# Attribute-holder class in the allocator and in build, and the name of the batch-norm parameter tile in ffn1

A Trainium2 kernel in raw Bass, reviewed for correctness before it was run.

## The reference

~~~python
import numpy as np
import jax
import jax.numpy as jnp
def _softmax(x, axis=-1):
    return jax.nn.softmax(x, axis=axis)
def _gelu(x):
    return jax.nn.gelu(x, approximate=True)
def _silu(x):
    return jax.nn.silu(x)
def _sigmoid(x):
    return jax.nn.sigmoid(x)
def _layernorm(x, axis=-1, eps=1e-05):
    m = jnp.mean(x, axis=axis, keepdims=True)
    v = jnp.var(x, axis=axis, keepdims=True)
    return (x - m) / jnp.sqrt(v + eps)
def _scatter_add(tgt, idx, src, axis=0):
    return tgt.at[idx].add(src)
def _segment_sum(src, seg, n):
    return jax.ops.segment_sum(src, seg, n)
kernel_name = 'mk_gnn_ffn_d2_gnn_r8_1d7e40'
def setup_inputs(seed: int=0):
    np.random.seed(seed)
    _w = jnp.asarray
    def _rec_inputs():
        import jax
        import jax.numpy as jnp
        _gk = jax.random.key(seed)
        x = -0.0003713 + 1 * jax.random.normal(jax.random.fold_in(_gk, 1), (6250, 256), jnp.float32)
        _s = jax.random.randint(jax.random.fold_in(_gk, 2), (100000,), 0, 6250, jnp.int32)
        _d = jax.random.randint(jax.random.fold_in(_gk, 3), (100000,), 0, 6250, jnp.int32)
        _loop = jnp.arange(6250, dtype=jnp.int32)
        src = jnp.concatenate([_s, _d, _loop])
        dst = jnp.concatenate([_d, _s, _loop])
        _o = jnp.argsort(dst, stable=True)
        src = src[_o]
        dst = dst[_o]
        edge_type_8 = jax.random.randint(jax.random.fold_in(_gk, 13), (206250,), 0, 8, jnp.int32)
        edge_weight = jax.random.uniform(jax.random.fold_in(_gk, 14), (206250,), jnp.float32, 0.0, 1)
        return (x, src, dst, edge_type_8, edge_weight)
    x, src, dst, edge_type_8, edge_weight = _rec_inputs()
    def _L0_gnn_setup():
        import jax, jax.numpy as jnp
        import numpy as np
        N_NODES = 6250
        N_EDGES = 100000
        IN_FEAT = 256
        OUT_FEAT = 256
        NUM_RELS = 8
        NUM_BASES = 8
        SUBMAT_IN = IN_FEAT // NUM_BASES
        SUBMAT_OUT = OUT_FEAT // NUM_BASES
        key = jax.random.key(seed)
        k_h, k_w, k_src, k_dst, k_rel, k_norm = jax.random.split(key, 6)
        h = jax.random.normal(k_h, (N_NODES, IN_FEAT), dtype=jnp.float32)
        weight = jax.random.normal(k_w, (NUM_RELS, NUM_BASES * SUBMAT_IN * SUBMAT_OUT), dtype=jnp.float32) * 0.05
        edge_src = jax.random.randint(k_src, (N_EDGES,), 0, N_NODES, dtype=jnp.int32)
        edge_dst = jax.random.randint(k_dst, (N_EDGES,), 0, N_NODES, dtype=jnp.int32)
        edge_rel = jax.random.randint(k_rel, (N_EDGES,), 0, NUM_RELS, dtype=jnp.int32)
        edge_norm = jax.random.uniform(k_norm, (N_EDGES,), dtype=jnp.float32)
        return {'h': h, 'weight': weight, 'edge_src': edge_src, 'edge_dst': edge_dst, 'edge_rel': edge_rel, 'edge_norm': edge_norm}
    _L0_gnn_all = _L0_gnn_setup()
    _L0_gnn_in = {k: v for k, v in _L0_gnn_all.items() if k in ('weight',)}
    del _L0_gnn_all
    def _L0_ffn_setup():
        import math
        import jax, jax.numpy as jnp
        import numpy as np
        CAPACITY_FACTOR = 1.25
        TOP_K = 2
        LN_EPS = 1e-05
        def _layer_norm(x, gamma, beta):
            mu = jnp.mean(x, axis=-1, keepdims=True)
            var = jnp.var(x, axis=-1, keepdims=True)
            return (x - mu) * jax.lax.rsqrt(var + LN_EPS) * gamma + beta
        key = jax.random.key(seed)
        ks = jax.random.split(key, 4)
        B, S, D, F, E = (8, 512, 256, 512, 8)
        x = jax.random.normal(ks[0], (B, S, D), dtype=jnp.float32)
        Wr = jax.random.normal(ks[1], (D, E), dtype=jnp.float32) / np.sqrt(D)
        br = jnp.zeros((E,), jnp.float32)
        W1 = jax.random.normal(ks[2], (E, D, F), dtype=jnp.float32) / np.sqrt(D)
        b1 = jnp.zeros((E, F), jnp.float32)
        W2 = jax.random.normal(ks[3], (E, F, D), dtype=jnp.float32) / np.sqrt(F)
        b2 = jnp.zeros((E, D), jnp.float32)
        gamma = jnp.ones((D,), jnp.float32)
        beta = jnp.zeros((D,), jnp.float32)
        return {'x': x, 'Wr': Wr, 'br': br, 'W1': W1, 'b1': b1, 'W2': W2, 'b2': b2, 'gamma': gamma, 'beta': beta}
    _L0_ffn_all = _L0_ffn_setup()
    _L0_ffn_in = {k: v for k, v in _L0_ffn_all.items() if k in ('Wr', 'br', 'W1', 'b1', 'W2', 'b2', 'gamma', 'beta')}
    del _L0_ffn_all
    def _L1_gnn_setup():
        import jax, jax.numpy as jnp
        import numpy as np
        N = 6250
        E = 100000
        IN_C = 256
        HEADS = 8
        OUT_C = 32
        key = jax.random.key(seed)
        k1, k2, k3, k4, k5 = jax.random.split(key, 5)
        x = jax.random.normal(k1, (N, IN_C), dtype=jnp.float32)
        edge_index = jax.random.randint(k2, (2, E), 0, N, dtype=jnp.int64)
        lim_W = float(np.sqrt(6.0 / (IN_C + HEADS * OUT_C)))
        lim_a = float(np.sqrt(6.0 / (HEADS + OUT_C)))
        W = jax.random.uniform(k3, (IN_C, HEADS * OUT_C), minval=-lim_W, maxval=lim_W, dtype=jnp.float32)
        a_src = jax.random.uniform(k4, (HEADS, OUT_C), minval=-lim_a, maxval=lim_a, dtype=jnp.float32)
        a_dst = jax.random.uniform(k5, (HEADS, OUT_C), minval=-lim_a, maxval=lim_a, dtype=jnp.float32)
        return {'x': x, 'edge_index': edge_index, 'W': W, 'a_src': a_src, 'a_dst': a_dst}
    _L1_gnn_all = _L1_gnn_setup()
    _L1_gnn_in = {k: v for k, v in _L1_gnn_all.items() if k in ('W', 'a_src', 'a_dst')}
    del _L1_gnn_all
    def _L1_ffn_setup():
        import jax, jax.numpy as jnp
        import numpy as np
        BN_EPS = 0.001
        def _bn(h, g, b, m, v):
            return g * (h - m) * jax.lax.rsqrt(v + BN_EPS) + b
        key = jax.random.key(seed)
        ks = jax.random.split(key, 8)
        B, F, Df = (256, 64, 256)
        E, H, D = (8, 256, 256)
        s1 = 1.0 / np.sqrt(Df)
        s2 = 1.0 / np.sqrt(H)
        return {'x': jax.random.normal(ks[0], (B, F, Df), jnp.float32), 'Wr': jax.random.normal(ks[1], (Df, E), jnp.float32) * s1, 'br': jnp.zeros((E,), jnp.float32), 'W1': jax.random.normal(ks[2], (E, Df, H), jnp.float32) * s1, 'b1': jnp.zeros((E, H), jnp.float32), 'g1': jnp.ones((E, H), jnp.float32), 'be1': jnp.zeros((E, H), jnp.float32), 'm1': jnp.zeros((E, H), jnp.float32), 'v1': jnp.ones((E, H), jnp.float32), 'W2': jax.random.normal(ks[3], (E, H, H), jnp.float32) * s2, 'b2': jnp.zeros((E, H), jnp.float32), 'g2': jnp.ones((E, H), jnp.float32), 'be2': jnp.zeros((E, H), jnp.float32), 'm2': jnp.zeros((E, H), jnp.float32), 'v2': jnp.ones((E, H), jnp.float32), 'Wo': jax.random.normal(ks[4], (E, H, D), jnp.float32) * s2, 'bo': jnp.zeros((E, D), jnp.float32)}
    _L1_ffn_all = _L1_ffn_setup()
    _L1_ffn_in = {k: v for k, v in _L1_ffn_all.items() if k in ('Wr', 'br', 'W1', 'b1', 'g1', 'be1', 'm1', 'v1', 'W2', 'b2', 'g2', 'be2', 'm2', 'v2', 'Wo', 'bo')}
    del _L1_ffn_all
    return {'x': x, 'src': src, 'dst': dst, 'edge_type_8': edge_type_8, 'edge_weight': edge_weight, 'L0_gnn_weight': _L0_gnn_in['weight'], 'L0_ffn_Wr': _L0_ffn_in['Wr'], 'L0_ffn_br': _L0_ffn_in['br'], 'L0_ffn_W1': _L0_ffn_in['W1'], 'L0_ffn_b1': _L0_ffn_in['b1'], 'L0_ffn_W2': _L0_ffn_in['W2'], 'L0_ffn_b2': _L0_ffn_in['b2'], 'L0_ffn_gamma': _L0_ffn_in['gamma'], 'L0_ffn_beta': _L0_ffn_in['beta'], 'L1_gnn_W': _L1_gnn_in['W'], 'L1_gnn_a_src': _L1_gnn_in['a_src'], 'L1_gnn_a_dst': _L1_gnn_in['a_dst'], 'L1_ffn_Wr': _L1_ffn_in['Wr'], 'L1_ffn_br': _L1_ffn_in['br'], 'L1_ffn_W1': _L1_ffn_in['W1'], 'L1_ffn_b1': _L1_ffn_in['b1'], 'L1_ffn_g1': _L1_ffn_in['g1'], 'L1_ffn_be1': _L1_ffn_in['be1'], 'L1_ffn_m1': _L1_ffn_in['m1'], 'L1_ffn_v1': _L1_ffn_in['v1'], 'L1_ffn_W2': _L1_ffn_in['W2'], 'L1_ffn_b2': _L1_ffn_in['b2'], 'L1_ffn_g2': _L1_ffn_in['g2'], 'L1_ffn_be2': _L1_ffn_in['be2'], 'L1_ffn_m2': _L1_ffn_in['m2'], 'L1_ffn_v2': _L1_ffn_in['v2'], 'L1_ffn_Wo': _L1_ffn_in['Wo'], 'L1_ffn_bo': _L1_ffn_in['bo']}
def reference(x, src, dst, edge_type_8, edge_weight, L0_gnn_weight, L0_ffn_Wr, L0_ffn_br, L0_ffn_W1, L0_ffn_b1, L0_ffn_W2, L0_ffn_b2, L0_ffn_gamma, L0_ffn_beta, L1_gnn_W, L1_gnn_a_src, L1_gnn_a_dst, L1_ffn_Wr, L1_ffn_br, L1_ffn_W1, L1_ffn_b1, L1_ffn_g1, L1_ffn_be1, L1_ffn_m1, L1_ffn_v1, L1_ffn_W2, L1_ffn_b2, L1_ffn_g2, L1_ffn_be2, L1_ffn_m2, L1_ffn_v2, L1_ffn_Wo, L1_ffn_bo):
    import jax
    import jax.numpy as jnp
    def _L0_gnn_ref(h, weight, edge_src, edge_dst, edge_rel, edge_norm):
        import jax, jax.numpy as jnp
        import numpy as np
        N_NODES = 6250
        N_EDGES = 100000
        IN_FEAT = 256
        OUT_FEAT = 256
        NUM_RELS = 8
        NUM_BASES = 8
        SUBMAT_IN = IN_FEAT // NUM_BASES
        SUBMAT_OUT = OUT_FEAT // NUM_BASES
        N, in_feat = h.shape
        R = weight.shape[0]
        msg = h[edge_src] * edge_norm[:, None]
        seg = edge_rel * N + edge_dst
        agg = jax.ops.segment_sum(msg, seg, num_segments=R * N)
        agg = agg.reshape(R, N, NUM_BASES, SUBMAT_IN)
        W = weight.reshape(R, NUM_BASES, SUBMAT_IN, SUBMAT_OUT)
        out = jnp.einsum('rnbi,rbio->nbo', agg, W)
        return out.reshape(N, NUM_BASES * SUBMAT_OUT)
    def _L0_ffn_ref(x, Wr, br, W1, b1, W2, b2, gamma, beta):
        import math
        import jax, jax.numpy as jnp
        import numpy as np
        CAPACITY_FACTOR = 1.25
        TOP_K = 2
        LN_EPS = 1e-05
        def _layer_norm(x, gamma, beta):
            mu = jnp.mean(x, axis=-1, keepdims=True)
            var = jnp.var(x, axis=-1, keepdims=True)
            return (x - mu) * jax.lax.rsqrt(var + LN_EPS) * gamma + beta
        B, S, D = x.shape
        E = Wr.shape[1]
        N = B * S
        K = TOP_K
        logits = jnp.mean(x, axis=1) @ Wr + br
        routing_weights = jax.nn.softmax(logits, axis=-1)
        capacity = float(math.ceil(N * CAPACITY_FACTOR / E))
        expected_loads = routing_weights.sum(axis=0) * (N / B)
        scale = jnp.where(expected_loads > capacity, capacity / expected_loads, 1.0)
        routing_weights = jax.nn.softmax(routing_weights * scale, axis=-1)
        rw_tok = jnp.broadcast_to(routing_weights[:, None, :], (B, S, E)).reshape(N, E)
        top_w, top_i = jax.lax.top_k(rw_tok, K)
        top_w = jax.nn.softmax(top_w, axis=-1)
        xf = x.reshape(N, D)
        h = jax.nn.gelu(jnp.einsum('nd,edf->enf', xf, W1) + b1[:, None, :], approximate=False)
        y = jnp.einsum('enf,efd->end', h, W2) + b2[:, None, :]
        w_dense = jnp.zeros((N, E), x.dtype).at[jnp.arange(N)[:, None], top_i].add(top_w)
        out = jnp.einsum('ne,end->nd', w_dense, y).reshape(B, S, D)
        out = _layer_norm(out + x, gamma, beta)
        return out
    def _L1_gnn_ref(x, edge_index, W, a_src, a_dst):
        import jax, jax.numpy as jnp
        import numpy as np
        N = 6250
        E = 100000
        IN_C = 256
        HEADS = 8
        OUT_C = 32
        n = x.shape[0]
        H, D = a_src.shape
        x_proj = (x @ W).reshape(n, H, D)
        alpha_src = jnp.einsum('nhd,hd->nh', x_proj, a_src)
        alpha_dst = jnp.einsum('nhd,hd->nh', x_proj, a_dst)
        row, col = (edge_index[0], edge_index[1])
        e = alpha_src[row] + alpha_dst[col]
        m = jax.ops.segment_max(e, col, num_segments=n)
        m = jnp.where(jnp.isfinite(m), m, 0.0)
        e_exp = jnp.exp(e - m[col])
        s = jax.ops.segment_sum(e_exp, col, num_segments=n)
        att = e_exp / (s[col] + 1e-16)
        out = jax.ops.segment_sum(att[:, :, None] * x_proj[row], col, num_segments=n)
        return out.reshape(n, H * D)
    def _L1_ffn_ref(x, Wr, br, W1, b1, g1, be1, m1, v1, W2, b2, g2, be2, m2, v2, Wo, bo):
        import jax, jax.numpy as jnp
        import numpy as np
        BN_EPS = 0.001
        def _bn(h, g, b, m, v):
            return g * (h - m) * jax.lax.rsqrt(v + BN_EPS) + b
        feat = jnp.mean(x, axis=0)
        w = jax.nn.softmax(feat @ Wr + br, axis=-1)
        h = jnp.einsum('bfd,edh->bfeh', x, W1) + b1
        h = jax.nn.relu(_bn(h, g1, be1, m1, v1))
        h = jnp.einsum('bfeh,ehk->bfek', h, W2) + b2
        h = jax.nn.relu(_bn(h, g2, be2, m2, v2))
        y = jnp.einsum('bfeh,ehd->bfed', h, Wo) + bo
        return jnp.einsum('bfed,fe->bfd', y, w)
    edge_index = jnp.stack([src, dst])
    x = x + _L0_gnn_ref(_layernorm(x, axis=-1), L0_gnn_weight, src, dst, edge_type_8, edge_weight)
    x = x + _L0_ffn_ref(_layernorm(x, axis=-1)[None], L0_ffn_Wr, L0_ffn_br, L0_ffn_W1, L0_ffn_b1, L0_ffn_W2, L0_ffn_b2, L0_ffn_gamma, L0_ffn_beta)[0]
    x = x + _L1_gnn_ref(_layernorm(x, axis=-1), edge_index, L1_gnn_W, L1_gnn_a_src, L1_gnn_a_dst)
    x = x + _L1_ffn_ref(_layernorm(x, axis=-1)[None], L1_ffn_Wr, L1_ffn_br, L1_ffn_W1, L1_ffn_b1, L1_ffn_g1, L1_ffn_be1, L1_ffn_m1, L1_ffn_v1, L1_ffn_W2, L1_ffn_b2, L1_ffn_g2, L1_ffn_be2, L1_ffn_m2, L1_ffn_v2, L1_ffn_Wo, L1_ffn_bo)[0]
    return x
_drawn_inputs = setup_inputs
def setup_inputs(seed=0):
    import zlib
    import numpy as np
    out = dict(_drawn_inputs(seed))
    spreads = {'L0_ffn_br': (0.0, 0.8),
     'L0_ffn_b1': (0.0, 0.421),
     'L0_ffn_b2': (0.0, 0.28),
     'L0_ffn_gamma': (1.0, 0.2),
     'L0_ffn_beta': (0.0, 0.1),
     'L1_ffn_br': (0.0, 0.8),
     'L1_ffn_b1': (0.0, 0.705),
     'L1_ffn_g1': (1.0, 0.6),
     'L1_ffn_be1': (0.0, 0.76),
     'L1_ffn_m1': (0.0, 0.724),
     'L1_ffn_v1': (1.0, 0.6),
     'L1_ffn_b2': (0.0, 0.519),
     'L1_ffn_g2': (1.0, 0.6),
     'L1_ffn_be2': (0.0, 0.574),
     'L1_ffn_m2': (0.0, 0.513),
     'L1_ffn_v2': (1.0, 0.6),
     'L1_ffn_bo': (0.0, 0.395)}
    factors = {'L0_ffn_Wr': 8.0, 'L1_gnn_a_dst': 64.0}
    for name, (base, spread) in spreads.items():
        noise = np.random.default_rng([zlib.crc32(name.encode()), seed]).standard_normal(out[name].shape)
        drawn = base * np.exp(spread * noise) if base else spread * noise
        out[name] = jnp.asarray(drawn.astype(out[name].dtype))
    for name, factor in factors.items():
        out[name] = (out[name] * factor).astype(out[name].dtype)
    return out
~~~

## The kernel before

This version passed the check below.

Parts that the change does not touch are left out, as marked.

~~~python
from contextlib import ExitStack
from types import SimpleNamespace
import numpy as np
import concourse.bass as bass
from concourse import mybir
ALU = mybir.AluOpType
ACT = mybir.ActivationFunctionType
AX = mybir.AxisListType.X
F32 = mybir.dt.float32
I32 = mybir.dt.int32
P = 128
N = 6250
D = 256
H = D // P
E = 206250
RELS = 8
HEADS = 8
HD = D // HEADS
EXPERTS = 8
F0 = 512
NODE_TILES = -(-N // P)
NP = NODE_TILES * P
LAST_ROWS = N - (NODE_TILES - 1) * P
GROUP = 4
GCOLS = GROUP * P
GROUPS = NODE_TILES // GROUP
assert NODE_TILES == GROUPS * GROUP + 1
TILES = -(-E // P)
BT = 16
BATCHES = -(-TILES // BT)
LAST_TILES = TILES - (BATCHES - 1) * BT
assert BATCHES % 2 == 1
BLOCKS = -(-TILES // P)
TPAD = BLOCKS * P
PAD_NODE = N
COLS = -(-(N + P) // P) * P
BANK = 512
ROW1 = D + HEADS
BIG = 1.0e38
LN_EPS = 1e-5
BN_EPS = 1e-3
CAPACITY = float(-(-(N * 5) // (4 * EXPERTS)))
def allocator(nc, ctx):
    a = SimpleNamespace()
    a.sb = lambda name, shape, dt=F32: ctx.enter_context(nc.sbuf_tensor(name, shape, dt))
    a.ps = lambda name, shape: ctx.enter_context(nc.psum_tensor(name, shape, F32))
    def bank(name, *shape):
        n = int(np.prod(shape))
        v = a.ps(name, [P, BANK])[:, 0:n]
        return v if len(shape) == 1 else v.rearrange("p (a b) -> p a b", b=shape[-1])
    a.bank = bank
    held = []
    def sem(name):
        held.append(nc.alloc_semaphore(name))
        return held[-1]
    def release():
        if held:
            nc.clear_and_free_semaphores(held)
            nc.all_engine_barrier()
    ctx.callback(release)
    a.sem = sem
    a.sems = lambda name, n: [a.sem(f"{name}{i}") for i in range(n)]
    return a
class Steps:
    def __init__(self, eng, sem, base=0, k=None):
        self.eng, self.sem, self.base, self.n, self.k = eng, sem, base, 0, k
    def done(self, ins):
        ins.then_inc(self.sem, 1)
        self.n += 1
    def wait(self):
        self.eng.wait_ge(self.sem, self.base + self.n)
    def then(self, ins):
        self.done(ins)
        self.wait()
def node_pairs(eng, emit):
    with eng.Fori(0, NODE_TILES // 2) as i:
        emit(i, 0, P)
        emit(i, 1, P)
    emit(NODE_TILES // 2, 0, LAST_ROWS)
def batch_pairs(eng, emit):
    with eng.Fori(0, BATCHES // 2) as i:
        emit(i, 0, BT)
        emit(i, 1, BT)
    emit(BATCHES // 2, 0, LAST_TILES)
def cols(start, n):
    return bass.ds(start, n)
def inverse_root(dve, st, x, guess, t):
    past_waits(dve, st.k)
    st.then(dve.tensor_scalar(t.bitcast(I32), x.bitcast(I32), 1, None, ALU.arith_shift_right))
    st.then(dve.tensor_scalar(guess.bitcast(I32), t.bitcast(I32), -1.0, float(0x5f3759df), ALU.mult, ALU.add))
    for _ in range(3):
        st.then(dve.tensor_tensor(t, guess, guess, ALU.mult))
        st.then(dve.tensor_tensor(t, t, x, ALU.mult))
        st.then(dve.tensor_scalar(t, t, -0.5, 1.5, ALU.mult, ALU.add))
        st.then(dve.tensor_tensor(guess, guess, t, ALU.mult))
INVERSE_ROOT_STEPS = 14
class Norm:
    STEPS, STEPS_ALONE = 3, 4 + INVERSE_ROOT_STEPS
    def __init__(self, a, k, name):
        self.stats, self.mv = a.sb(name + "stats", [P, 6]), a.sb(name + "mv", [P, 2])
        self.rstd, self.tmp = a.sb(name + "rstd", [P, 1]), a.sb(name + "tmp", [P, 1])
        self.asked, self.rooted = a.sem(name + "asked"), a.sem(name + "rooted")
        self.k = k
    def apply(self, dve, st, m, x, out, r):
        past_waits(dve, self.k)
        st.then(dve.bn_stats(self.stats[:r, :], x))
        past_waits(dve, self.k)
        dve.bn_aggr(self.mv[:r, :], self.stats[:r, :]).then_inc(self.asked, 1)
        dve.wait_ge(self.rooted, m + 1)
        st.then(dve.reciprocal(self.rstd[:r, :], self.rstd[:r, :]))
        st.then(dve.tensor_scalar(out, x, self.mv[:r, 0:1], self.rstd[:r, 0:1], ALU.subtract, ALU.mult))
    def root(self, act, m, r):
        act.wait_ge(self.asked, m + 1)
        act.activation(self.rstd[:r, :], self.mv[:r, 1:2], ACT.Sqrt, bias=self.k.eps[:r, :]
                       ).then_inc(self.rooted, 1)
    def apply_alone(self, dve, st, x, out, r):
        past_waits(dve, self.k)
        st.then(dve.bn_stats(self.stats[:r, :], x))
        past_waits(dve, self.k)
        st.then(dve.bn_aggr(self.mv[:r, :], self.stats[:r, :]))
        var = self.mv[:r, 1:2]
        st.then(dve.tensor_scalar(var, var, LN_EPS, None, ALU.add))
        inverse_root(dve, st, var, self.rstd[:r, :], self.tmp[:r, :])
        st.then(dve.tensor_scalar(out, x, self.mv[:r, 0:1], self.rstd[:r, 0:1], ALU.subtract, ALU.mult))
def past_waits(eng, k):
    eng.sem_inc(k.passed, 1)
def constants(nc, k):
    with ExitStack() as ctx:
        a = allocator(nc, ctx)
        diff = a.sb("diff", [P, P], I32)
        column = a.sb("column", [P, P], I32)
        made, s = a.sem("iota_made"), a.sem("const_steps")
        t_ps = a.bank("t_ps", P)
        t_done = a.sem("e8t_turned")
# ... lines 135 to 276 left out
def relation_table(nc, k, g):
    with ExitStack() as ctx:
# ... lines 279 to 294 left out
        PER = Norm.STEPS + 1
# ... lines 296 to 458 left out
def gnn0_nodes(nc, k, g):
    with ExitStack() as ctx:
# ... lines 461 to 472 left out
        PER = Norm.STEPS + 1
# ... lines 474 to 534 left out
def route(nc, k, g):
    X = EXPERTS
    with ExitStack() as ctx:
        a = allocator(nc, ctx)
        mean = a.sb("mean", [P, H])
        wr = a.sb("wr0", [P, H, X])
        br = a.sb("br0", [1, X])
# ... lines 542 to 580 left out
        def _(pe):
            pe.wait_ge(small, 32)
            pe.wait_ge(to_pe, 1)
            for h in range(H):
                ins = pe.matmul(lg_ps[0:1, :], mean[:, h:h + 1], wr[:, h, :], start=(h == 0), stop=(h == H - 1))
            ins.then_inc(pe_done, 1)
            pe.wait_ge(to_pe, 2)
# ... lines 588 to 597 left out
        def _(dve):
# ... lines 599 to 602 left out
            st.then(dve.tensor_scalar(low[:], low[:], 0.0, None, ALU.is_gt))
            st.then(dve.tensor_reduce(mean[:], k.node_sums[:], AX, ALU.add))
            st.then(dve.tensor_scalar(mean[:], mean[:], 1.0 / N, None, ALU.mult))
            dve.sem_inc(to_pe, 1)
            dve.wait_ge(pe_done, 1)
# ... lines 608 to 657 left out
def ffn0(nc, k, g):
    C = 2 * F0 // P
    with ExitStack() as ctx:
# ... lines 661 to 668 left out
        prod = a.sb("fprod", [P, D])
        gamma, beta, asrc = (a.sb(n, [P, D]) for n in ("gamma", "beta", "asrc"))
        wp = a.sb("wp", [P, H, D])
        norm_ = Norm(a, k, "f")
# ... lines 673 to 703 left out
        def _(sp):
            for t, name in ((gamma, "L0_ffn_gamma"), (beta, "L0_ffn_beta")):
                sp.dma_start(t[:], g[name].rearrange("(a d) -> a d", a=1).broadcast_to([P, D])).then_inc(small, 16)
            sp.dma_start(asrc[:], g["L1_gnn_a_src"].rearrange("(a h) d -> a (h d)", a=1).broadcast_to([P, D])
# ... lines 708 to 797 left out
        def _(dve):
            dve.wait_ge(small, 64)
            NPER, RPER = 2 * Norm.STEPS_ALONE + 3, 4
            def norms(gi, t, r):
# ... lines 802 to 809 left out
                st.then(dve.tensor_tensor(y[:r, :], y[:r, :], gamma[:r, :], ALU.mult))
                st.then(dve.tensor_tensor(y[:r, :], y[:r, :], beta[:r, :], ALU.add))
                st.then(dve.tensor_tensor(x1[:r, t, :], x1[:r, t, :], y[:r, :], ALU.add))
                dve.sem_inc(x2_done, 1)
# ... lines 814 to 835 left out
def gnn1_edges(nc, k):
    with ExitStack() as ctx:
# ... lines 838 to 942 left out
                                  start=True, stop=True)
                    pe.matmul(win[t % 4][0:HEADS, 2, :], prob[:, t:BT * HEADS:BT], hot_t[:],
                              start=True, stop=True).then_inc(used[t], 1)
            batch_pairs(pe, sums)
        @block.vector
        def _(dve):
            for t in range(BT):
                dve.sem_inc(added[t], 1)
            st0 = Steps(dve, zeroed, 0, k)
            st0.done(dve.memset(chain[:], -BIG))
            st0.then(dve.memset(k.acc_s[:], 0.0))
            st0.done(dve.memset(k.acc[:, 0, :], 0.0))
            st0.then(dve.memset(k.acc[:, 1, :], 0.0))
            PER = 17
            def batch(i, par, tiles):
                b = 2 * i + par
                st = Steps(dve, s, PER * b, k)
                fl = starts[par]
                st.done(dve.tensor_copy(ends[:], k.ends8[:, cols(2 * BT * b, 2 * BT + 1)]))
                dve.wait_ge(a_turned, b + 2)
                dve.wait_ge(st_load[par], 16 * (i + 1))
                st.then(dve.tensor_tensor_scan(local[:, 0:P], fl[:, 0:P], a_ps, -BIG, ALU.add, ALU.max))
                st.then(dve.tensor_tensor_scan(local[:, P:2 * P][:, ::-1], fl[:, 1:P + 1][:, ::-1],
                                               local[:, 0:P][:, ::-1], -BIG, ALU.add, ALU.max))
                st.then(dve.tensor_tensor(spread[:], k.tile_of[:].unsqueeze(1).broadcast_to([P, 2, BT]),
                                          local[:, P - 1:P + 1].unsqueeze(2).broadcast_to([P, 2, BT]), ALU.mult))
                dve.sem_inc(to_pe, 1)
                dve.wait_ge(pe_small, 3 * b + 1)
                lastfirst = small_ps[0:HEADS, 0, 0:2 * BT]
                st.done(dve.tensor_tensor_scan(chain[:, 2:2 * BT + 1:2], k.both8[:, cols(BT * b, BT)],
                                               lastfirst[:, 0:BT], chain[:, 0:1], ALU.add, ALU.max))
                st.then(dve.tensor_copy(chain[:, 1:2 * BT:2], lastfirst[:, BT:2 * BT]))
                st.then(dve.tensor_tensor_scan(joined[:, ::-1], ends[:, ::-1], chain[:, ::-1], -BIG,
                                               ALU.add, ALU.max))
                dve.sem_inc(to_pe, 1)
                st.then(dve.tensor_tensor(gap[:], chain[:, 0:1], joined[:, 0:1], ALU.subtract))
                dve.sem_inc(gap_made, 1)
                st.then(dve.tensor_copy(chain[:, 0:1], chain[:, 2 * BT:2 * BT + 1]))
                dve.wait_ge(pe_small, 3 * b + 2)
                for j in range(2):
                    st.done(dve.tensor_tensor(picked[:, j, :], small_ps[:, 1, 2 * j:2 * (BT + j) - 1:2],
                                              k.tile_of[:], ALU.mult))
                st.wait()
                st.then(dve.tensor_reduce(edge_max[:], picked[:], AX, ALU.add))
                st.then(dve.tensor_tensor_scan(m1[:], fl[:, 0:P], local[:, P:2 * P], edge_max[:, 0:1],
                                               ALU.add, ALU.max))
                st.then(dve.tensor_tensor_scan(m2[:, ::-1], fl[:, 1:P + 1][:, ::-1], m1[:, ::-1],
                                               edge_max[:, 1:2], ALU.add, ALU.max))
                st.then(dve.tensor_tensor(m1[:], a_ps, m2[:], ALU.subtract))
                dve.sem_inc(to_pe, 1)
                _, bases = nc.values_load_multi_w_load_instructions(
                    k.base[0:1, cols(b * BT, tiles)], engines=[dve.engine], min_val=0, max_val=COLS - P)
                dve.wait_ge(pe_small, 3 * b + 3)
                dve.wait_ge(added[BT - 1], b + 1)
                one = k.acc[:, :, cols(bases[0], 1)]
                st.done(dve.tensor_tensor(one, one, fade_ps.unsqueeze(2), ALU.mult))
                one_s = k.acc_s[:, cols(bases[0], 1)]
                st.then(dve.tensor_tensor(one_s, one_s, fade[:], ALU.mult))
                assert st.n == PER
                def one_hot(t):
                    dve.wait_ge(used[(t - 4) % BT], b + 3 if t >= 4 else b + 2)
                    dve.tensor_scalar(onehot[t % 4][:], k.iota[:], off[par][:, t:t + 1], None, ALU.is_equal
                                      ).then_inc(hot[t], 1)
                    rows = ring[:, par * BT + t, 0:D].rearrange("p (h d) -> p h d", h=HEADS)
                    dve.tensor_tensor(rows, rows, prob[:, t:BT * HEADS:BT].unsqueeze(2).broadcast_to(
                        [P, HEADS, HD]), ALU.mult).then_inc(hot[t], 1)
                dve.wait_ge(p_done, b + 3)
                dve.wait_ge(staged, b + 1)
                one_hot(0)
                one_hot(1)
                for t in range(tiles):
                    if t + 2 < tiles:
                        one_hot(t + 2)
                    dve.wait_ge(used[t], b + 3)
                    dve.wait_ge(added[(t - 1) % BT], b + 2 if t else b + 1)
                    sums = k.acc[:, :, cols(bases[t], P)]
                    sums_s = k.acc_s[:, cols(bases[t], P)]
                    dve.tensor_tensor(sums_s, sums_s, win[t % 4][0:HEADS, 2, :], ALU.add)
                    dve.tensor_tensor(sums, sums, win[t % 4][:, 0:H, :], ALU.add).then_inc(added[t], 1)
            batch_pairs(dve, batch)
            dve.wait_ge(added[LAST_TILES - 1], BATCHES + 1)
def ffn1(nc, k, g, out):
    X = EXPERTS
    CH = H
    with ExitStack() as ctx:
        a = allocator(nc, ctx)
        wa, wb, wo = (a.sb(n, [P, X, H, D]) for n in ("wa", "wb", "wo"))
        wr = a.sb("wr1", [P, H, X])
        br = a.sb("br1", [P, X])
        bo = a.sb("bo", [X, D])
        par_ = a.sb("bn_rows", [X * CH, 10, P])
        bn_t = a.sb("bn_tmp", [X * CH, 4, P])
        bn = a.sb("bn", [P, 4, X * CH])
        y = a.sb("y", [P, NODE_TILES, D])
        gate = a.sb("gate", [P, NODE_TILES, X])
        xn = a.sb("exn", [P, D])
        agg = a.sb("agg", [P, D])
        rden, lg, ex = a.sb("rden", [P, HEADS]), a.sb("lg", [P, X]), a.sb("ex", [P, X])
        nmax, esum = a.sb("nmax", [P, 1]), a.sb("esum", [P, 1])
        gate_n, gate_t = a.sb("gate_n", [P, X]), a.sb("gate_t", [X, P])
        sums, sums_s = a.sb("esums", [P, H, P]), a.sb("esums_s", [HEADS, P])
        xt = a.sb("ext", [P, H, P])
        norm_ = Norm(a, k, "e")
        h1 = [a.sb(f"h1_{i}", [P, CH, GCOLS]) for i in range(2)]
        h2 = [a.sb(f"h2_{i}", [P, CH, GCOLS]) for i in range(2)]
        p1 = [a.bank(f"p1_{i}", GCOLS) for i in range(CH)]
        p2 = [a.bank(f"p2_{i}", GCOLS) for i in range(CH)]
        py = [a.bank(f"py_{i}", D) for i in range(2)]
        f_ps = a.bank("f_ps", 4, P)
        g_ps = a.bank("g_ps", 4, P)
        w_load, p_load, y_load = a.sem("w_load"), a.sem("p_load"), a.sem("y_load")
        s, bn_turned, bn_ready = a.sem("esteps"), a.sem("bn_turned"), a.sem("bn_ready")
        bn_steps = a.sem("bn_steps")
        m1, k1, m2, k2 = a.sem("m1s"), a.sem("k1s"), a.sem("m2s"), a.sem("k2s")
        ym, yt = a.sem("ym"), a.sem("yt")
        pe_fin, act_fin, to_pe, to_act = a.sem("pe_fin"), a.sem("act_fin"), a.sem("fin_pe"), a.sem("fin_act")
        o_sem = a.sem("out_stored")
        block = ctx.enter_context(nc.Block())
        rows16 = "e (c p) -> (e c) p"
        names = ["v1", "g1", "b1", "m1", "be1", "v2", "g2", "b2", "m2", "be2"]
        whole = (NODE_TILES - 1) * P
        FIN0 = 4 + Norm.STEPS_ALONE
        FPER = FIN0 + 7
        PE_FIN, TO_PE, ACT_FIN = 5, 3, 5
        order = []
        for e in range(X + 2):
            order += [(1, e)] * (e < X) + [(2, e - 1)] * (1 <= e <= X) + [(3, e - 2)] * (e >= 2)
        STAGES = 5
        def weave(gi, mine, ahead, piece, fin):
            todo = [(stage, t, r) for t, r in enumerate(ahead) for stage in range(STAGES)]
            for layer, e in order if mine else ():
                piece(gi, layer, e, mine)
                if todo:
                    stage, t, r = todo.pop(0)
                    fin(gi + 1, stage, t, r)
            for stage, t, r in todo:
                fin(gi + 1, stage, t, r)
        def all_groups(eng, piece, fin):
            weave(-1, [], [P] * GROUP, piece, fin)
            with eng.Fori(0, GROUPS - 1) as i:
                weave(i, [P] * GROUP, [P] * GROUP, piece, fin)
            weave(GROUPS - 1, [P] * GROUP, [LAST_ROWS], piece, fin)
            weave(GROUPS, [LAST_ROWS], [], piece, fin)
        def y_count(gi, e, t, mine):
            return GROUP * X * gi + len(mine) * e + t
        @block.sync
        def _(sp):
            sp.dma_start(y[:, 0:NODE_TILES - 1, :], k.x2_d[0:whole, :].rearrange("(t p) d -> p t d", p=P)
                         ).then_inc(y_load, 16)
            sp.dma_start(y[:LAST_ROWS, NODE_TILES - 1, :], k.x2_d[whole:N, :]).then_inc(y_load, 16)
            for i, n in enumerate(names):
                sp.dma_start(par_[:, i, :], g[f"L1_ffn_{n}"].rearrange(rows16, p=P)).then_inc(p_load, 16)
            sp.dma_start(wr[:], g["L1_ffn_Wr"].rearrange("(h p) x -> p h x", p=P)).then_inc(p_load, 16)
            sp.dma_start(br[:], g["L1_ffn_br"].rearrange("(a x) -> a x", a=1).broadcast_to([P, X])
                         ).then_inc(p_load, 16)
            sp.dma_start(bo[:], g["L1_ffn_bo"]).then_inc(p_load, 16)
            for w, n in ((wa, "W1"), (wb, "W2"), (wo, "Wo")):
                for e in range(X):
                    sp.dma_start(w[:, e, :, :], g[f"L1_ffn_{n}"][e].rearrange("(h p) d -> p h d", p=P)
                                 ).then_inc(w_load, 16)
            with sp.Fori(0, GROUPS) as gi:
                sp.wait_ge(yt, GROUP * X * gi + GROUP * X + 2)
                sp.dma_start(out[cols(gi * GCOLS, GCOLS), :].rearrange("(t p) d -> p t d", p=P),
                             y[:, cols(gi * GROUP, GROUP), :]).then_inc(o_sem, 16)
            sp.wait_ge(yt, GROUP * X * GROUPS + X + 2)
            sp.dma_start(out[whole:N, :], y[:LAST_ROWS, NODE_TILES - 1, :]).then_inc(o_sem, 16)
            sp.wait_ge(o_sem, 16 * (GROUPS + 1))
        @block.tensor
        def _(pe):
            pe.sem_inc(k1, 2)
            pe.sem_inc(k2, 2)
            pe.sem_inc(yt, 2)
            pe.wait_ge(bn_ready, 1)
            for i in range(4):
                ins = pe.transpose(g_ps[:, i, 0:X * CH], bn_t[:, i, :], k.ident[0:X * CH, 0:X * CH])
            ins.then_inc(bn_turned, 1)
            pe.wait_ge(bn_ready, 2)
            pe.wait_ge(p_load, 16 * 13)
            def fin(gi, stage, t, r):
                n = GROUP * gi + t
                if stage == 0:
                    pe.wait_ge(act_fin, ACT_FIN * n + 2)
                    if not (isinstance(n, int) and n == 0):
                        pe.wait_ge(s, FPER * n)
                    for h in range(H):
                        pe.transpose(f_ps[:r, h, :], sums[:, h, :r], k.ident[:])
                    pe.transpose(g_ps[:r, 2, 0:HEADS], sums_s[:, :r],
                                 k.ident[0:HEADS, 0:HEADS]).then_inc(pe_fin, 1)
                if stage == 1:
                    pe.wait_ge(to_pe, TO_PE * n + 1)
                    for h in range(H):
                        ins = pe.transpose(f_ps[:, 2 + h, :r], xn[:r, h * P:(h + 1) * P], k.ident[:r, :r])
                    ins.then_inc(pe_fin, 1)
                if stage == 2:
                    pe.wait_ge(act_fin, ACT_FIN * n + 3)
                    for h in range(H):
                        ins = pe.matmul(g_ps[:r, 2, 0:X], xt[:, h, :r], wr[:, h, :],
                                        start=(h == 0), stop=(h == H - 1))
                    ins.then_inc(pe_fin, 1)
                if stage == 3:
                    pe.wait_ge(to_pe, TO_PE * n + 2)
                    pe.transpose(g_ps[0:X, 2, :r], gate_n[:r, :], k.ident[:r, :r]).then_inc(pe_fin, 1)
                if stage == 4:
                    pe.wait_ge(to_pe, TO_PE * n + 3)
                    pe.matmul(g_ps[:r, 0:2, :].rearrange("p a b -> p (a b)"), gate_t[:, :r], bo[:],
                              start=True, stop=True).then_inc(pe_fin, 1)
            def piece(gi, layer, e, mine):
                m = sum(mine)
                if layer == 1:
                    if e == 0:
                        pe.wait_ge(act_fin, ACT_FIN * (GROUP * gi + len(mine)))
                    for c in range(CH):
                        pe.wait_ge(k1, CH * X * gi + CH * e + c + 1)
                        for h in range(H):
                            ins = pe.matmul(p1[c][:, :m], wa[:, e, h, c * P:(c + 1) * P],
                                            k.acc[:, h, cols(gi * GCOLS, m)], start=(h == 0), stop=(h == H - 1))
                        ins.then_inc(m1, 1)
                elif layer == 2:
                    pe.wait_ge(k1, CH * X * gi + CH * e + CH + 2)
                    for c in range(CH):
                        pe.wait_ge(k2, CH * X * gi + CH * e + c + 1)
                        for h in range(CH):
                            ins = pe.matmul(p2[c][:, :m], wb[:, e, h, c * P:(c + 1) * P],
                                            h1[e % 2][:, h, :m], start=(h == 0), stop=(h == CH - 1))
                        ins.then_inc(m2, 1)
                else:
                    pe.wait_ge(k2, CH * X * gi + CH * e + CH + 2)
                    for t, r in enumerate(mine):
                        q = y_count(gi, e, t, mine)
                        pe.wait_ge(yt, q + 1)
                        b = (t if len(mine) > 1 else e) % 2
                        for h in range(CH):
                            ins = pe.matmul(py[b][:r, 0:D], h2[e % 2][:, h, t * P:t * P + r], wo[:, e, h, :],
                                            start=(h == 0), stop=(h == CH - 1))
                        ins.then_inc(ym, 1)
            weights = [0]
            def piece_after_load(gi, layer, e, mine):
                if not weights[0]:
                    weights[0] = 1
                    pe.wait_ge(w_load, 16 * 3 * X)
                piece(gi, layer, e, mine)
            all_groups(pe, piece_after_load, fin)
        @block.scalar
        def _(act):
            act.wait_ge(bn_ready, 2)
            def fin(gi, stage, t, r):
                n = GROUP * gi + t
                here = cols(gi * GCOLS + t * P, r)
                if stage == 0:
                    act.copy(sums[:, :, :r], k.acc[:, :, here]).then_inc(act_fin, 1)
                    act.copy(sums_s[:, :r], k.acc_s[:, here]).then_inc(act_fin, 1)
                if stage == 1:
                    act.wait_ge(pe_fin, PE_FIN * n + 2)
                    act.copy(xt[:, :, :r], f_ps[:, 2:4, :r]).then_inc(act_fin, 1)
                    act.copy(k.acc[:, :, here], f_ps[:, 2:4, :r]).then_inc(act_fin, 1)
                if stage == 2:
                    act.wait_ge(to_act, n + 1)
                    act.activation(ex[:r, :], lg[:r, :], ACT.Exp, bias=nmax[:r, :], accum_out=esum[:r, :]
                                   ).then_inc(act_fin, 1)
            def piece(gi, layer, e, mine):
                m = sum(mine)
                if layer == 3:
                    return
                made, kept, src, dst, j = ((m1, k1, p1, h1, 0), (m2, k2, p2, h2, 2))[layer - 1]
                for c in range(CH):
                    act.wait_ge(made, CH * X * gi + CH * e + c + 1)
                    q = CH * e + c
                    act.activation(dst[e % 2][:, c, :m], src[c][:, :m], ACT.Relu, scale=bn[:, j, q:q + 1],
                                   bias=bn[:, j + 1, q:q + 1]).then_inc(kept, 1)
            all_groups(act, piece, fin)
        @block.vector
        def _(dve):
            st = Steps(dve, bn_steps, 0, k)
            dve.wait_ge(p_load, 16 * 13)
            for j in range(2):
                v = par_[:, 5 * j, :]
                st.then(dve.tensor_scalar(v, v, BN_EPS, None, ALU.add))
                inverse_root(dve, st, v, bn_t[:, 2 * j, :], bn_t[:, 2 * j + 1, :])
            for j in range(2):
                _, gam, b, mean, beta = (par_[:, 5 * j + i, :] for i in range(5))
                scale, shift = bn_t[:, 2 * j, :], bn_t[:, 2 * j + 1, :]
                st.done(dve.tensor_tensor(shift, b, mean, ALU.subtract))
                st.then(dve.tensor_tensor(scale, scale, gam, ALU.mult))
                st.then(dve.tensor_tensor(shift, shift, scale, ALU.mult))
                st.then(dve.tensor_tensor(shift, shift, beta, ALU.add))
            dve.sem_inc(bn_ready, 1)
            dve.wait_ge(bn_turned, 1)
            st.then(dve.tensor_copy(bn[:], g_ps[:, :, 0:X * CH]))
            dve.sem_inc(bn_ready, 1)
            dve.wait_ge(y_load, 32)
            def fin(gi, stage, t, r):
                n = GROUP * gi + t
                st = Steps(dve, s, FPER * n + (0, FIN0, FIN0, FIN0 + 5, FIN0 + 6)[stage], k)
                row = y[:r, cols(n, 1), :].rearrange("p a d -> p (a d)")
                if stage == 0:
                    dve.wait_ge(pe_fin, PE_FIN * n + 1)
                    st.then(dve.tensor_scalar(rden[:r, :], g_ps[:r, 2, 0:HEADS], 1e-16, None, ALU.add))
                    st.then(dve.reciprocal(rden[:r, :], rden[:r, :]))
                    st.then(dve.tensor_tensor(
                        agg[:r, :].rearrange("p (h d) -> p h d", h=HEADS),
                        f_ps[:r, 0:H, :].rearrange("p a (b d) -> p (a b) d", d=HD),
                        rden[:r, :].unsqueeze(2).broadcast_to([r, HEADS, HD]), ALU.mult))
                    st.then(dve.tensor_tensor(row, row, agg[:r, :], ALU.add))
                    norm_.apply_alone(dve, st, row, xn[:r, :], r)
                    assert st.n == FIN0
                    dve.sem_inc(to_pe, 1)
                if stage == 2:
                    dve.wait_ge(pe_fin, PE_FIN * n + 3)
                    st.then(dve.tensor_tensor(lg[:r, :], g_ps[:r, 2, 0:X], br[:r, :], ALU.add))
                    st.then(dve.tensor_reduce(nmax[:r, :], lg[:r, :], AX, ALU.max, negate=True))
                    dve.sem_inc(to_act, 1)
                    dve.wait_ge(act_fin, ACT_FIN * n + 5)
                    st.then(dve.reciprocal(esum[:r, :], esum[:r, :]))
                    st.done(dve.tensor_scalar(gate[:r, cols(n, 1), :].rearrange("p a x -> p (a x)"), ex[:r, :],
                                              esum[:r, 0:1], None, ALU.mult))
                    st.then(dve.tensor_scalar(gate_n[:r, :], ex[:r, :], esum[:r, 0:1], None, ALU.mult))
                    dve.sem_inc(to_pe, 1)
                if stage == 3:
                    dve.wait_ge(pe_fin, PE_FIN * n + 4)
                    st.then(dve.tensor_copy(gate_t[:, :r], g_ps[0:X, 2, :r]))
                    dve.sem_inc(to_pe, 1)
                if stage == 4:
                    dve.wait_ge(pe_fin, PE_FIN * n + 5)
                    st.then(dve.tensor_tensor(row, row, g_ps[:r, 0:2, :].rearrange("p a b -> p (a b)"), ALU.add))
            def piece(gi, layer, e, mine):
                if layer != 3:
                    return
                for t, r in enumerate(mine):
                    n = GROUP * gi + t
                    q = y_count(gi, e, t, mine)
                    b = (t if len(mine) > 1 else e) % 2
                    dve.wait_ge(ym, q + 1)
                    if e == 0:
                        if t == 0:
                            dve.wait_ge(s, FPER * (GROUP * gi + len(mine)))
                    else:
                        dve.wait_ge(yt, q - len(mine) + 3)
                    row = y[:r, cols(n, 1), :].rearrange("p a d -> p (a d)")
                    dve.scalar_tensor_tensor(row, py[b][:r, 0:D], gate[:r, cols(n, 1), e:e + 1].rearrange(
                        "p a x -> p (a x)"), row, ALU.mult, ALU.add).then_inc(yt, 1)
            all_groups(dve, piece, fin)
def build(nc, g, out):
    with ExitStack() as ctx:
        a = allocator(nc, ctx)
        k = SimpleNamespace()
        def dram(name, shape, dt=F32):
            return nc.dram_tensor(name, shape, dt, kind="Internal").ap()
        k.table0_d = dram("table0", (RELS * NP, D))
        k.table1_d = dram("table1", (N, ROW1))
        k.x1_d, k.x2_d = dram("x1", (NP, D)), dram("x2", (NP, D))
        k.starts_d = dram("starts_d", (HEADS, TPAD, P + 1))
        k.ends_d, k.both_d = dram("ends_d", (TPAD, 2)), dram("both_d", (TPAD,))
        k.base_d = dram("base_d", (TPAD,), I32)
        k.acc = a.sb("acc", [P, H, COLS])
        k.acc_s = a.sb("acc_s", [HEADS, COLS])
        k.got0, k.got1 = a.sems("got0_", 2 * BT), a.sems("got1_", 2 * BT)
        k.passed = a.sem("passed")
        k.ident, k.iota = a.sb("ident", [P, P]), a.sb("iota", [P, P])
        k.head_of, k.head_of_t = a.sb("head_of", [P, HEADS]), a.sb("head_of_t", [HEADS, P])
        k.tile_of, k.head_rows = a.sb("tile_of", [P, BT]), a.sb("head_rows", [HEADS, D])
        k.ones = a.sb("ones", [1, P])
        k.eps = a.sb("eps", [P, 1])
        k.node_sums = a.sb("node_sums", [P, H, NODE_TILES])
        constants(nc, k)
        with ExitStack() as graph:
            b = allocator(nc, graph)
            k.meta = b.sb("meta", [P, 4, TPAD])
            k.base = b.sb("base", [1, TPAD], I32)
            k.ends8, k.both8 = b.sb("ends8", [HEADS, 2 * TPAD]), b.sb("both8", [HEADS, TPAD])
            edge_tables(nc, k, g)
            relation_table(nc, k, g)
            gnn0_edges(nc, k)
            gnn0_nodes(nc, k, g)
            with ExitStack() as experts:
                c = allocator(nc, experts)
                k.w1 = c.sb("w1", [P, 2, H, F0])
                k.w2 = c.sb("w2", [P, 2, F0 // P, D])
                k.b1, k.b2 = c.sb("b1", [P, 2, F0 // P]), c.sb("b2", [1, D])
                route(nc, k, g)
                ffn0(nc, k, g)
            gnn1_edges(nc, k)
        ffn1(nc, k, g, out)
NAMES = ["x", "src", "dst", "edge_type_8", "edge_weight", "L0_gnn_weight", "L0_ffn_Wr", "L0_ffn_br",
         "L0_ffn_W1", "L0_ffn_b1", "L0_ffn_W2", "L0_ffn_b2", "L0_ffn_gamma", "L0_ffn_beta", "L1_gnn_W",
         "L1_gnn_a_src", "L1_gnn_a_dst", "L1_ffn_Wr", "L1_ffn_br", "L1_ffn_W1", "L1_ffn_b1", "L1_ffn_g1",
         "L1_ffn_be1", "L1_ffn_m1", "L1_ffn_v1", "L1_ffn_W2", "L1_ffn_b2", "L1_ffn_g2", "L1_ffn_be2",
         "L1_ffn_m2", "L1_ffn_v2", "L1_ffn_Wo", "L1_ffn_bo"]
def kernel(**inputs):
    import concourse.bacc as bacc
    from concourse.bass_utils import run_bass_kernel_spmd
    nc = bacc.Bacc("TRN2", target_bir_lowering=False, num_devices=1)
    arrays, g = {}, {}
    for name in NAMES:
        arr = np.ascontiguousarray(inputs[name])
        arrays[f"in_{name}"] = arr
        g[name] = nc.dram_tensor(f"in_{name}", arr.shape, mybir.dt.from_np(arr.dtype), kind="ExternalInput").ap()
    out = nc.dram_tensor("out", (N, D), F32, kind="ExternalOutput").ap()
    build(nc, g, out)
    r = run_bass_kernel_spmd(nc, [arrays], core_ids=[0])
    return r.results[0]["out"]
~~~

## The change

The change tidies the kernel's Python without altering the program it builds. A small local class `Named` takes the place of `SimpleNamespace` as the attribute holder for the allocator and for the shared state `k`, so the `types` import goes away. In `ffn1` the variable for the packed batch-norm rows is renamed from `par_` to `bn_par`. Tensors, semaphores, instructions and their order are meant to stay as they were.

~~~diff
--- before.py
+++ after.py
@@ -1,6 +1,5 @@
 from contextlib import ExitStack
-from types import SimpleNamespace
 import numpy as np
 import concourse.bass as bass
 from concourse import mybir
 ALU = mybir.AluOpType
@@ -39,10 +38,12 @@
 BIG = 1.0e38
 LN_EPS = 1e-5
 BN_EPS = 1e-3
 CAPACITY = float(-(-(N * 5) // (4 * EXPERTS)))
+class Named:
+    pass
 def allocator(nc, ctx):
-    a = SimpleNamespace()
+    a = Named()
     a.sb = lambda name, shape, dt=F32: ctx.enter_context(nc.sbuf_tensor(name, shape, dt))
     a.ps = lambda name, shape: ctx.enter_context(nc.psum_tensor(name, shape, F32))
     def bank(name, *shape):
         n = int(np.prod(shape))
@@ -1029,9 +1030,9 @@
         wa, wb, wo = (a.sb(n, [P, X, H, D]) for n in ("wa", "wb", "wo"))
         wr = a.sb("wr1", [P, H, X])
         br = a.sb("br1", [P, X])
         bo = a.sb("bo", [X, D])
-        par_ = a.sb("bn_rows", [X * CH, 10, P])
+        bn_par = a.sb("bn_rows", [X * CH, 10, P])
         bn_t = a.sb("bn_tmp", [X * CH, 4, P])
         bn = a.sb("bn", [P, 4, X * CH])
         y = a.sb("y", [P, NODE_TILES, D])
         gate = a.sb("gate", [P, NODE_TILES, X])
@@ -1090,9 +1091,9 @@
             sp.dma_start(y[:, 0:NODE_TILES - 1, :], k.x2_d[0:whole, :].rearrange("(t p) d -> p t d", p=P)
                          ).then_inc(y_load, 16)
             sp.dma_start(y[:LAST_ROWS, NODE_TILES - 1, :], k.x2_d[whole:N, :]).then_inc(y_load, 16)
             for i, n in enumerate(names):
-                sp.dma_start(par_[:, i, :], g[f"L1_ffn_{n}"].rearrange(rows16, p=P)).then_inc(p_load, 16)
+                sp.dma_start(bn_par[:, i, :], g[f"L1_ffn_{n}"].rearrange(rows16, p=P)).then_inc(p_load, 16)
             sp.dma_start(wr[:], g["L1_ffn_Wr"].rearrange("(h p) x -> p h x", p=P)).then_inc(p_load, 16)
             sp.dma_start(br[:], g["L1_ffn_br"].rearrange("(a x) -> a x", a=1).broadcast_to([P, X])
                          ).then_inc(p_load, 16)
             sp.dma_start(bo[:], g["L1_ffn_bo"]).then_inc(p_load, 16)
@@ -1214,13 +1215,13 @@
         def _(dve):
             st = Steps(dve, bn_steps, 0, k)
             dve.wait_ge(p_load, 16 * 13)
             for j in range(2):
-                v = par_[:, 5 * j, :]
+                v = bn_par[:, 5 * j, :]
                 st.then(dve.tensor_scalar(v, v, BN_EPS, None, ALU.add))
                 inverse_root(dve, st, v, bn_t[:, 2 * j, :], bn_t[:, 2 * j + 1, :])
             for j in range(2):
-                _, gam, b, mean, beta = (par_[:, 5 * j + i, :] for i in range(5))
+                _, gam, b, mean, beta = (bn_par[:, 5 * j + i, :] for i in range(5))
                 scale, shift = bn_t[:, 2 * j, :], bn_t[:, 2 * j + 1, :]
                 st.done(dve.tensor_tensor(shift, b, mean, ALU.subtract))
                 st.then(dve.tensor_tensor(scale, scale, gam, ALU.mult))
                 st.then(dve.tensor_tensor(shift, shift, scale, ALU.mult))
@@ -1283,9 +1284,9 @@
             all_groups(dve, piece, fin)
 def build(nc, g, out):
     with ExitStack() as ctx:
         a = allocator(nc, ctx)
-        k = SimpleNamespace()
+        k = Named()
         def dram(name, shape, dt=F32):
             return nc.dram_tensor(name, shape, dt, kind="Internal").ap()
         k.table0_d = dram("table0", (RELS * NP, D))
         k.table1_d = dram("table1", (N, ROW1))
~~~

## The check

The check is the build for the chip, then a run in the instruction-level simulator with its race detector on. The run must end, and the outputs must be finite and agree with the reference within bounds. The ways it can end:

A. it passes
B. a data race: two accesses to the same memory (SBUF, PSUM or DRAM) that nothing orders, a PSUM bank conflict among them
C. a semaphore race: a wait that different increments can meet, or an increment or clear that is not ordered with a wait and can change what the wait sees
D. deadlock or hang: instructions wait on each other for ever, whether the build finds the cycle, the simulator stops, or the run times out
E. NaN or inf turns up in an output or on the way
F. wrong values: finite, but they differ from the reference by more than the check allows
G. a read of memory that was never written or still holds another tile's data, or an access out of bounds
H. the build refuses the kernel: no space, an operand or instruction that the hardware rules do not allow, or a check of the builder such as low-precision accumulation
I. the chip stops the program with an error

## The review, before the run

The edit touches only Python names. A fault could come from a leftover old name, a behavioural difference between the two holder classes, or a rename that now selects another buffer.

**Leftover `SimpleNamespace`.** The import is removed. The two visible uses, `a = SimpleNamespace()` in `allocator` and `k = SimpleNamespace()` in `build`, both become `Named()`. A third use in the parts left out would raise a NameError while the kernel is being built. None of the visible phases needs one: each takes its allocator from `allocator(nc, ctx)` and its state from `k`. The hunk offsets agree with one import line removed and two class lines added. This is the place that deserves the least trust.

**Holder behaviour.** `SimpleNamespace()` was called without keywords, so an empty class accepts the same call. The lambdas `a.sb`, `a.ps` and `a.sems`, and the stored functions `bank` and `sem`, are set on the instance. Python therefore does not bind them as methods, and `a.sb(name, shape, dt)` receives the same arguments. `release` closes over `held`, not over the class. `class Named` stands at module level before `allocator`, so it exists when called. Each call makes a new instance, so allocators share no state.

**Leftover `par_`.** `ffn1` is shown whole. The old name occurred in the allocation, the parameter DMA, `v = ...` and the five-way unpack. All four now say `bn_par`. No other `bn_par` exists there to shadow; `bn`, `bn_t`, `bn_ready` and `bn_turned` are distinct. `par` in `gnn1_edges` is a separate local.

**Same tile, same layout.** The tensor is still named `"bn_rows"` with shape `[X * CH, 10, P]`, that is [16, 10, 128], allocated at the same position. SBUF addresses and space do not move.

**Ordering on that tile.** Ten row loads plus `wr`, `br` and `bo` each add 16 to `p_load`, giving 208. The Vector engine waits on `16 * 13`, the full sum, before reading `v`. The tensor engine waits on the same value before its `fin` work. No partial sum is waited on.

**Batch-norm arithmetic.** `names` runs v, g, b, m, be twice, so `5 * j` is the variance and the unpack order `_, gam, b, mean, beta` matches. `inverse_root` writes `bn_t` rows 2j and 2j+1. The second row is scratch and is then overwritten by `shift`. The result is (b − mean)·rstd·g + be, as in the reference.

**Step counts.** `bn_steps` takes 2·(1 + 14) + 2·4 + 1 = 39, through an unchanged `Steps` object. `FIN0` is 4 + 18 = 22. Stages 0, 2, 3 and 4 give 22 + 5 + 1 + 1 = 29 = `FPER`. `PE_FIN` has five increments per tile and `TO_PE` three, with two copies, two copies and one Exp for `ACT_FIN`.

**PSUM in the setup.** Four transposes write `g_ps[:, i, 0:16]` after `bn_ready` reaches 1, and `bn_turned` orders the copy to `bn`. The tensor engine waits for `bn_ready` 2 before it reuses the bank. All of this is as before.

**Remaining phases.** No semaphore, loop bound, DMA shape, dtype or PSUM bank is edited. `k.passed` is still set in `build` before `constants(nc, k)`, so `past_waits` finds it. Instructions and numerics equal those of the version that passed.

Every visible suspicion closes. What remains is an old name in a part that was left out.

A 96%, B 0.5%, C 0.5%, D 0.5%, E 0.2%, F 0.5%, G 0.3%, H 1.3%, I 0.2%

Forecast: A

## The result

The version passed the check.

## Which parts matter

Each of these was run through the same check:

- the change without its part at lines 2 to 2 (from `from types import SimpleNamespace`) of the kernel before: passed the check

## Why

The change edits Python names only, and every visible name resolves to an equivalent object. That the emitted program is the same as before is a reading of the diff; no run compared the two instruction streams. The pass is consistent with it.

**The holder class.** `a = Named()` and `k = Named()` replace two calls that took no keywords, so an empty class accepts them. `a.sb`, `a.ps`, `a.bank`, `a.sem` and `a.sems` are assigned on the instance, so Python does not bind them as methods and their arguments are unchanged. Each call makes a fresh instance, so the allocators of the different phases stay apart. `held` belongs to each `allocator` call, so `release` clears the same semaphores as before. The slip here would be a third use of `SimpleNamespace` kept after the import went. It would raise a NameError when that line ran (not run).

The run with the import line kept also passed. With the rest of the change in place, keeping or removing that line therefore makes no difference to the check. The full version passed with the line gone, so nothing that ran still needed the old name.

**The renamed tile.** The variable appeared in four places in `ffn1`:

- the allocation, `bn_par = a.sb("bn_rows", [X * CH, 10, P])`;
- the load, `sp.dma_start(bn_par[:, i, :], ...)`;
- `v = bn_par[:, 5 * j, :]`;
- the unpack over `bn_par[:, 5 * j + i, :]`.

All four carry the new name. The string `"bn_rows"`, the shape [16, 10, 128] and the position among the allocations stay, so nothing asks for a different layout. Missing one use would be a NameError when its engine function ran (not run).

A worse slip would be a name already taken. The engine functions look the variable up when they run, and `bn = a.sb("bn", [P, 4, X * CH])` follows two lines after this allocation. Renaming to `bn` would have pointed the loads at a tile with a middle size of 4 while `i` runs to 9 (not run). `bn_par` is used for nothing else in `ffn1`.

**Order on that tile.** Ten row loads and those of `wr`, `br` and `bo` each add 16 to `p_load`, which gives 208. The Vector engine executes `dve.wait_ge(p_load, 16 * 13)` before it reads `v`. That is the whole sum, so no partial count can let a read through early. Waiting for 160, the ten row loads alone, could have been met while some rows were in flight (not run). The rename changes none of these increments and waits.

**Order around the batch-norm setup.** The four transposes into `g_ps` come after the first `bn_ready`, and the copy to `bn` comes after `bn_turned`. The tensor and scalar engines wait for `bn_ready` at 2 before their per-tile work. Inside the setup, `Steps` counts 2 · 15 + 2 · 4 + 1 = 39 on `bn_steps`, and the per-tile count 22 + 5 + 1 + 1 = 29 equals `FPER`. Apart from the renamed variable, these lines are the same before and after.

**What stays unsettled.** The only part left out in a separate run is the removal of the import line. The class replacement and the rename were each tested only as parts of a passing whole.

## On a chip

Nothing shown reports a run on a chip, of this version or of the earlier one; the code gives no reason for the two to differ there. The Trainium skill's page "ScalarE: Activation LUTs" says activation functions are table approximations with a loose generation budget for sqrt, which the kernel uses in `Norm.root`, so agreement within the bounds on a chip would have to be measured.

## The review in hindsight

The forecast was right. The deciding step was to treat the edit as a question of names: both visible `SimpleNamespace()` calls replaced, all four uses of `par_` renamed, and the new name free within `ffn1`. Keeping `"bn_rows"`, its shape and its position then closed the question of layout.

The one open doubt, a further `SimpleNamespace` in the parts left out, was named as the least trusted place with its symptom, a NameError during the build. It could not be closed from the printed lines. The pass settles it for the code that ran.

The counts of `p_load`, `bn_steps` and `FPER` check out, though the edit changes none of the increments and waits they count. The review looked for shadowing by comparing the new name with its neighbours but did not spell out why that matters: the engine functions resolve the name when they run, so a later assignment of the same name, made before they run, would win.

## What to carry to other kernels

For a change of names only, list every use of the old name and check that the new one is free in the whole scope, including assignments made after the one renamed, since nested functions look names up when they run. Check that the tensor's string name, shape and place in the allocation order are unchanged. For a swapped helper class, check how it is constructed and whether functions are stored on the instance or on the class. Before an import is removed, look for any remaining use of its names, also in code that the check may not run; here the check passed with the line and without it.
